# A change to a kernel

A Trainium2 kernel in raw Bass for eight cores. Each change is traced through the code before it is run; then its result is given, and at the end why.

## The inputs

From the reference program:

~~~python
kernel_name = 'mk_seq_preln_d1_jaxref_2048_332231'
def setup_inputs(seed: int = 0):
    np.random.seed(seed)
    _w = jnp.asarray
    def _L0_attn_setup():
        import jax, jax.numpy as jnp
        import numpy as np
        B, S, QD = (2, 4096, 2048)
        H, D = (32, 64)
        INNER = H * D
        key = jax.random.key(seed)
        ks = jax.random.split(key, 6)
        scale = 1.0 / np.sqrt(QD)
        return {'hidden_states': jax.random.normal(ks[0], (B, S, QD), dtype=jnp.float32), 'Wq': jax.random.normal(ks[1], (QD, INNER), dtype=jnp.float32) * scale, 'Wk': jax.random.normal(ks[2], (QD, INNER), dtype=jnp.float32) * scale, 'Wv': jax.random.normal(ks[3], (QD, INNER), dtype=jnp.float32) * scale, 'Wo': jax.random.normal(ks[4], (INNER, QD), dtype=jnp.float32) * (1.0 / np.sqrt(INNER)), 'bo': jax.random.normal(ks[5], (QD,), dtype=jnp.float32) * 0.01}
    _L0_attn_in = _L0_attn_setup()
    def _L0_ffn_setup():
        import jax, jax.numpy as jnp
        import numpy as np
        E, TOP_K, D, H = (8, 2, 2048, 1408)
        B, S = (2, 2048)
        key = jax.random.key(seed)
        ks = jax.random.split(key, 8)
        x = jax.random.normal(ks[0], (B, S, D), dtype=jnp.float32)
        gate_w = jax.random.normal(ks[1], (E, D), dtype=jnp.float32) * (1.0 / np.sqrt(D))
        gate_b = jax.random.normal(ks[2], (E,), dtype=jnp.float32) * 0.01
        bias = jnp.zeros((E,), dtype=jnp.float32)
        w1 = jax.random.normal(ks[3], (E, H, D), dtype=jnp.float32) * (1.0 / np.sqrt(D))
        b1 = jax.random.normal(ks[4], (E, H), dtype=jnp.float32) * 0.01
        w2 = jax.random.normal(ks[5], (E, D, H), dtype=jnp.float32) * (1.0 / np.sqrt(H))
        b2 = jax.random.normal(ks[6], (E, D), dtype=jnp.float32) * 0.01
        return {'x': x, 'gate_w': gate_w, 'gate_b': gate_b, 'bias': bias, 'w1': w1, 'b1': b1, 'w2': w2, 'b2': b2}
    _L0_ffn_in = _L0_ffn_setup()
    _d = {
        "L0_attn_hidden_states": _L0_attn_in["hidden_states"],
        "L0_attn_Wq": _L0_attn_in["Wq"],
        "L0_attn_Wk": _L0_attn_in["Wk"],
        "L0_attn_Wv": _L0_attn_in["Wv"],
        "L0_attn_Wo": _L0_attn_in["Wo"],
        "L0_attn_bo": _L0_attn_in["bo"],
        "L0_ffn_gate_w": _L0_ffn_in["gate_w"],
        "L0_ffn_gate_b": _L0_ffn_in["gate_b"],
        "L0_ffn_bias": _L0_ffn_in["bias"],
        "L0_ffn_w1": _L0_ffn_in["w1"],
        "L0_ffn_b1": _L0_ffn_in["b1"],
        "L0_ffn_w2": _L0_ffn_in["w2"],
        "L0_ffn_b2": _L0_ffn_in["b2"],
    }
    _x0 = _d["L0_attn_hidden_states"]
    _d["L0_attn_hidden_states"] = jax.random.normal(jax.random.fold_in(jax.random.key(seed), 1), (1, 8192, 2048), dtype=_x0.dtype)
    del _x0
    return _d
~~~

## The kernel

This version passes the check below. Parts that the changes do not touch are left out, as marked.

~~~python
import contextlib
import numpy as np
import ml_dtypes
import concourse.bass as bass
import concourse.mybir as mybir
from concourse.bass_utils import run_bass_kernel_spmd
F32 = mybir.dt.float32
BF16 = mybir.dt.bfloat16
I32 = mybir.dt.int32
U32 = mybir.dt.uint32
AF = mybir.ActivationFunctionType
ALU = mybir.AluOpType
AX = mybir.AxisListType
NCORES = 8
TOK = 1024
NTT = TOK // 128
D = 2048
NDT = D // 128
NPAIR = 16
FF = 1408
NHT = 11
NE = 8
KV_TOK = 8192
NKT = KV_TOK // 128
NG = NKT // 4
NB = 2 * NTT + NE - 1
EPS = 1e-5
FC = [(0, 512), (512, 1024), (1024, 1408)]
HG = [(0, 4), (4, 8), (8, 11)]
FAR = 1000000.0
def build_nc():
    nc = bass.Bass("TRN2", target_bir_lowering=False,
                   dynamic_dma_scratch_size=16384)
    def din(name, shape, dt=F32):
        return nc.dram_tensor(name, shape, dt, kind="ExternalInput").ap()
    def dtmp(name, shape, dt=BF16):
        return nc.dram_tensor(name, shape, dt, kind="Internal").ap()
    xr = din("xr", [KV_TOK, D])
    xt = din("xt", [NKT, 128, D])
# ... lines 40 to 52 left out
    cf32 = din("cf32", [128, 162])
    out = nc.dram_tensor("out", [TOK, D], F32, kind="ExternalOutput").ap()
# ... lines 55 to 60 left out
    xnt = dtmp("xnt", [128, NDT, TOK])
    xn2 = dtmp("xn2", [TOK, D])
    meand = dtmp("meand", [NG, 512], F32)
    rstdd = dtmp("rstdd", [2, 512], F32)
    RW = nc.alloc_sbuf_tensor("RW", [128, 65536], BF16)
    RX = nc.alloc_sbuf_tensor("RX", [128, 16384], BF16)
    RM = nc.alloc_sbuf_tensor("RM", [128, 10272], F32)
    RB = nc.alloc_sbuf_tensor("RB", [128, 1024], F32)
    cb = nc.alloc_sbuf_tensor("cb", [128, 512], BF16)
    cf = nc.alloc_sbuf_tensor("cf", [128, 162], F32)
    gw = nc.alloc_sbuf_tensor("gw", [128, NDT * NE], BF16)
    mv = nc.alloc_sbuf_tensor("mv", [128, 2 * NKT], F32)
    rstd = nc.alloc_sbuf_tensor("rstd", [128, NKT], F32)
    st = nc.alloc_sbuf_tensor("st", [128, 24], F32)
    ve = nc.alloc_sbuf_tensor("ve", [128, 8], F32)
    sd = nc.alloc_sbuf_tensor("sd", [128, 8], F32)
    gbb = nc.alloc_sbuf_tensor("gbb", [128, 16], F32)
    PS = nc.alloc_psum_tensor("PS", [128, 4096], F32)
    def bank(b, n=512):
        return PS[:, 512 * b:512 * b + n]
    def bank16(b):
        return PS[:].bitcast(BF16)[:, 1024 * b:1024 * b + 1024]
# ... lines 83 to 85 left out
    ones = cb[:, 384:512]
# ... lines 87 to 90 left out
    rm16 = RM[:].bitcast(BF16)
    def wspace(s, n=8192):
        return RW[:, 8192 * s:8192 * s + n]
    def xc_slot(n):
        return RX[:, 2048 * (n % 8):2048 * (n % 8) + 2048]
    def row_slot(r):
        return RM[:, 1024 * (r % 3):1024 * (r % 3) + 1024]
    def xt_slot(r):
        return RM[:, 3072 + 1024 * (r % 3):3072 + 1024 * (r % 3) + 1024]
    def k_slot(q, t):
        o = 12288 + 512 * (4 * (q % 2) + t)
        return rm16[:, o:o + 512]
    def v_slot(q, t):
        o = 12288 + 4096 + 520 * (4 * (q % 2) + t)
        return rm16[:, o:o + 520]
    v_all = rm16[:, 16384:16384 + 4160]
    def bc(i):
        return RB[:, 512 * i:512 * i + 512]
    def xnT(dt):
        return RW[:, 1024 * dt:1024 * dt + 1024]
    def wq_pair(p):
        return RW[:, 16384 + 2048 * p:16384 + 2048 * p + 2048]
    def wo_pair(p):
        o = 49152 + 2048 * p if p < 8 else 16384 + 2048 * (p - 8)
        return RW[:, o:o + 2048]
    def attnT(p):
        return RX[:, 1024 * p:1024 * p + 1024]
    def x1_tile(t):
        if t < 2:
            return RM[:, 2048 * t:2048 * t + 2048]
        rwf = RW[:].bitcast(F32)
        if t < 6:
            return rwf[:, 2048 * (t - 2):2048 * (t - 2) + 2048]
        return rwf[:, 16384 + 2048 * (t - 6):16384 + 2048 * (t - 6) + 2048]
# ... lines 125 to 127 left out
    def qT(p):
        return rm16[:, 16384 + 1024 * (p % 2):16384 + 1024 * (p % 2) + 1024]
    dn = RM[:, 9216:10240]
    def xn2_t(t):
        return rm16[:, 12288 + 2048 * (t % 2):12288 + 2048 * (t % 2) + 2048]
    def xn2T_t(t):
        return rm16[:, 16384 + 2048 * (t % 2):16384 + 2048 * (t % 2) + 2048]
# ... lines 135 to 171 left out
    def xg(b):
        return RX[:, 6144 + 2048 * (b % 2):6144 + 2048 * (b % 2) + 2048]
    def xTb(b):
        return RX[:, 10240 + 2048 * (b % 2):10240 + 2048 * (b % 2) + 2048]
    def ybuf(b):
        return RM[:, 2048 * (b % 2):2048 * (b % 2) + 2048]
# ... lines 178 to 183 left out
    def sem(name):
        return ctx.enter_context(nc.semaphore(name))
    const_in = sem("const_in")
# ... lines 187 to 192 left out
    row_in = [sem("row_in%d" % i) for i in range(3)]
    xt_in = [sem("xt_in%d" % i) for i in range(3)]
    mean_out = sem("mean_out")
    bc_in = [sem("bc_in%d" % i) for i in range(2)]
    xnt_out = sem("xnt_out")
    xnt_in = sem("xnt_in")
# ... lines 199 to 215 left out
    stats_done = sem("stats_done")
    ve_rdy = sem("ve_rdy")
    sd_rdy = sem("sd_rdy")
    rstd_rdy = sem("rstd_rdy")
    sub_done = sem("sub_done")
    proj_mm = sem("proj_mm")
    proj_evac = sem("proj_evac")
# ... lines 223 to 227 left out
    den_rdy = sem("den_rdy")
# ... lines 229 to 262 left out
    NI = NG * 32
    def bc_count(g, i):
        if g < 2:
            return g + 1
        return 2 + (g - i) // 2
    def sync_program(E):
        E.dma_start(out=cb[:], in_=cbf).then_inc(const_in, 16)
        E.dma_start(out=cf[:], in_=cf32).then_inc(const_in, 16)
        E.dma_start(out=gbb[:, 0:NE], in_=gate_b.to_broadcast([128, NE])).then_inc(const_in, 16)
        E.dma_start(out=gbb[:, NE:2 * NE], in_=bias_e.to_broadcast([128, NE])).then_inc(const_in, 16)
        for g in range(NG):
            def xt_piece(r):
                if r >= 3:
                    E.wait_ge(sub_done, r - 2)
                E.dma_start(out=xt_slot(r), in_=xt[r // 2, :, 1024 * (r % 2):1024 * (r % 2) + 1024]
                            ).then_inc(xt_in[r % 3], 16)
            for r in range(8 * g, 8 * g + 8):
                if r >= 3:
                    E.wait_ge(stats_done, r - 2)
                n = r // 2
                E.dma_start(out=row_slot(r), in_=xr[128 * n:128 * n + 128,
                                                    1024 * (r % 2):1024 * (r % 2) + 1024]
                            ).then_inc(row_in[r % 3], 16)
            for r in range(8 * g, 8 * g + 3):
                xt_piece(r)
            E.wait_ge(rstd_rdy, g + 1)
            mcol = mv[:].rearrange("p (n two) -> p n two", two=2)[:, 4 * g:4 * g + 4, 0]
            with nc.allow_non_contiguous_dma(reason="512 means"):
                E.dma_start(out=meand[g].rearrange("(t p) -> p t", p=128),
                            in_=mcol).then_inc(mean_out, 16)
                if g < 2:
                    E.dma_start(out=rstdd[g].rearrange("(t p) -> p t", p=128),
                                in_=rstd[:, 4 * g:4 * g + 4]).then_inc(mean_out, 16)
            E.wait_ge(mean_out, 16 * (2 * (g + 1) if g < 2 else g + 3))
            if 1 <= g < 4:
                E.wait_ge(sub_done, 8 if g == 1 else 16)
            elif g >= 4:
                E.wait_ge(sub_done, 8 * (g - 1))
            i = 0 if g < 2 else g % 2
            E.dma_start(out=bc(i), in_=meand[g:g + 1, :].to_broadcast([128, 512])
                        ).then_inc(bc_in[i], 16)
            if g < 2:
                E.dma_start(out=bc(1), in_=rstdd[g:g + 1, :].to_broadcast([128, 512])
                            ).then_inc(bc_in[1], 16)
            for r in range(8 * g + 3, 8 * g + 8):
                xt_piece(r)
            if g < 2:
                for n in range(4 * g, 4 * g + 4):
                    E.wait_ge(sub_done, 2 * n + 2)
                    E.dma_start(out=xnt[:, :, 128 * n:128 * n + 128],
                                in_=xc_slot(n).rearrange("p (dt k) -> p dt k", dt=NDT)
                                ).then_inc(xnt_out, 16)
        last = 32 * (NG - 1)
        E.wait_ge(xnt_out, 16 * NTT)
        E.wait_ge(proj_mm, last + 8)
        E.dma_start(out=RW[:, 0:16384].rearrange("p (dt k) -> p dt k", dt=NDT),
                    in_=xnt).then_inc(xnt_in, 16)
        E.wait_ge(wq_cast, 16 * 4)
        for s in range(4):
            E.wait_ge(proj_mm, last + 4 * (s + 3))
            E.dma_start(out=wspace(2 + s).rearrange("p (a k) -> p a k", a=4),
                        in_=wqb[4 * s:4 * s + 4].rearrange("a p k -> p a k")
                        ).then_inc(wq_in[s], 16)
        E.wait_ge(wo_cast, 16 * 4)
        E.wait_ge(proj_mm, NI)
        for s in range(2):
            E.dma_start(out=wspace(6 + s).rearrange("p (a k) -> p a k", a=4),
                        in_=wob[512 * s:512 * s + 512, :].rearrange("(a p) k -> p a k", p=128)
                        ).then_inc(wo_in[s], 16)
        E.wait_ge(sub_done, 2 * NKT)
        E.dma_start(out=bo_bc, in_=bo.to_broadcast([128, D])).then_inc(bo_in, 16)
        for t in range(2):
            E.dma_start(out=x1_tile(t), in_=xr[128 * t:128 * t + 128, :]).then_inc(x1_in[t], 16)
        E.wait_ge(q_mm, 8)
        for s in range(2):
# ... lines 338 to 341 left out
        for t in range(2, NTT):
            E.dma_start(out=x1_tile(t), in_=xr[128 * t:128 * t + 128, :]).then_inc(x1_in[t], 16)
        E.wait_ge(we_cast, 16 * 48)
        E.dma_start(out=w1p[2], in_=w1b[2][0:128, :]).then_inc(we_first[2], 16)
        for t in range(NTT - 1):
            E.wait_ge(ln2_nat, t + 1)
            E.dma_start(out=xn2[128 * t:128 * t + 128, :], in_=xn2_t(t)).then_inc(xn2_out[t % 2], 16)
            E.dma_start(out=out[128 * t:128 * t + 128, :], in_=x1_tile(t)).then_inc(out_head if t < 2 else out_init, 16)
        E.wait_ge(wo_mm, 4 * NTT)
        E.dma_start(out=w1p[0], in_=w1b[0][0:128, :]).then_inc(we_first[0], 16)
        t = NTT - 1
        E.wait_ge(ln2_nat, t + 1)
        E.dma_start(out=xn2[128 * t:128 * t + 128, :], in_=xn2_t(t)).then_inc(xn2_out[t % 2], 16)
        E.dma_start(out=w1p[1], in_=w1b[1][0:128, :]).then_inc(we_first[1], 16)
        E.wait_ge(bb_cast, 32)
        E.wait_ge(xb_rdy, NTT)
        E.dma_start(out=b1_bc, in_=b1b[0:1, :].to_broadcast([128, FF])).then_inc(b_first, 16)
        E.dma_start(out=b2_bc, in_=b2b[0:1, :].to_broadcast([128, D])).then_inc(b_first, 16)
        for i in range(3):
            E.dma_start(out=w2p[i], in_=w2b[i][0:128, :]).then_inc(we_first[3 + i], 16)
        E.dma_start(out=out[128 * t:128 * t + 128, :], in_=x1_tile(t)).then_inc(out_init, 16)
# ... lines 363 to 365 left out
    def gpsimd_program(E):
# ... lines 367 to 373 left out
        E.dma_start(out=gw[:], in_=gwt).then_inc(gw_in, 16)
        E.dma_start(out=b1b, in_=b1).then_inc(bb_cast, 16)
        E.dma_start(out=b2b, in_=b2).then_inc(bb_cast, 16)
        m = 0
        def pace():
            E.wait_ge(proj_mm, 32 + (15 * m) // 2)
# ... lines 380 to 408 left out
        def gather(b):
            E.indirect_dma_start(
                out=xg(b), out_offset=None, in_=xn2,
                in_offset=bass.IndirectOffsetOnAxis(ap=idx[:, b:b + 1], axis=0),
                bounds_check=last_tok, oob_is_err=False).then_inc(xg_in[b % 2], 16)
        def load(dst, table, ix, b, bound, s):
            E.indirect_dma_start(
                out=dst, out_offset=None, in_=table,
                in_offset=bass.IndirectOffsetOnAxis(ap=ix[:, b:b + 1], axis=0),
                bounds_check=bound, oob_is_err=False).then_inc(s, 16)
# ... lines 419 to 421 left out
        for b in range(NB):
# ... lines 423 to 431 left out
            if b + 2 < NB:
                E.wait_ge(xT_mm, 2 * b + 4 if b + 1 < NB else 0)
                gather(b + 2)
            E.wait_ge(yt_done, 4 * b + 4)
            if b + 1 < NB:
                load(b2_bc, b2b, bidx, b + 1, last_exp, b2_in)
            if b == 0:
                E.wait_ge(out_head, 16 * 2)
                E.wait_ge(out_init, 16 * (NTT - 2))
            else:
                E.wait_ge(y_out, 16 * b)
# ... lines 443 to 447 left out
    def vector_program(E):
        done = [0]
        def step(ins):
            ins.then_inc(dve_self, 1)
            done[0] += 1
            E.wait_ge(dve_self, done[0])
        def stats_group(g):
            for t in range(4):
                n = 4 * g + t
                for h in range(2):
                    r = 2 * n + h
                    E.wait_ge(row_in[r % 3], 16 * (r // 3 + 1))
                    E.bn_stats(st[:, 12 * h:12 * h + 6], row_slot(r)[:, 0:512])
                    E.bn_stats(st[:, 12 * h + 6:12 * h + 12],
                               row_slot(r)[:, 512:1024]).then_inc(stats_done, 1)
                E.wait_ge(stats_done, 2 * n + 2)
                step(E.bn_aggr(mv[:, 2 * n:2 * n + 2], st[:, 0:24]))
            var = mv[:].rearrange("p (n two) -> p n two", two=2)[:, 4 * g:4 * g + 4, 1]
            E.tensor_scalar_add(ve[:, 0:4], var, EPS).then_inc(ve_rdy, 1)
            E.wait_ge(sd_rdy, g + 1)
            E.reciprocal(rstd[:, 4 * g:4 * g + 4], sd[:, 0:4]).then_inc(rstd_rdy, 1)
        def sub_group(g):
            if g >= 2:
                E.wait_ge(proj_mm, 32 * (g - 1))
            i = 0 if g < 2 else g % 2
            E.wait_ge(bc_in[i], 16 * bc_count(g, i))
            if g < 2:
                E.wait_ge(bc_in[1], 16 * bc_count(g, 1))
            for t in range(4):
                n = 4 * g + t
                mean = bc(i)[:, 128 * t:128 * t + 128].unsqueeze(1).to_broadcast([128, 8, 128])
                for h in range(2):
                    r = 2 * n + h
                    E.wait_ge(xt_in[r % 3], 16 * (r // 3 + 1))
                    src = xt_slot(r).rearrange("p (dt k) -> p dt k", dt=8)
                    dst = xc_slot(n)[:, 1024 * h:1024 * h + 1024].rearrange(
                        "p (dt k) -> p dt k", dt=8)
                    if g < 2:
                        rs = bc(1)[:, 128 * t:128 * t + 128].unsqueeze(1).to_broadcast(
                            [128, 8, 128])
                        step(E.tensor_tensor(src, src, mean, ALU.subtract))
                        E.tensor_tensor(dst, src, rs, ALU.mult).then_inc(sub_done, 1)
                    else:
                        E.tensor_tensor(dst, src, mean, ALU.subtract).then_inc(sub_done, 1)
        E.wait_ge(const_in, 16 * 4)
        step(E.tensor_add(gbb[:, 0:NE], gbb[:, 0:NE], gbb[:, NE:2 * NE]))
        for g in range(NG):
            stats_group(g)
            sub_group(g)
        E.wait_ge(kv_mm, 4 * NG)
        for bk in range(6):
            np_ = 3 if bk < 5 else 1
# ... lines 500 to 504 left out
            E.tensor_tensor(
                ksr[:, 384 * bk:384 * bk + 128 * np_].rearrange("p (a k) -> p a k", k=128),
                mb, acc[:, :, 128:129].to_broadcast([128, np_, 128]),
                ALU.mult).then_inc(kvl_rdy, 1)
        for p in range(NPAIR):
            E.wait_ge(att_mm, p + 1)
            E.tensor_scalar_max(dn, PS[:, 2048:3072], 1e-6).then_inc(den_rdy, 1)
            E.wait_ge(den_inv, p + 1)
            E.tensor_mul(attnT(p), PS[:, 1024:2048], dn).then_inc(att_mul, 1)
        def res_chunk(t, c):
            bk = ((6, 7, 0, 1) if t % 2 == 0 else (2, 3, 4, 5))[c]
            xs = x1_tile(t)[:, 512 * c:512 * c + 512]
            if c == 0:
                E.wait_ge(xb_rdy, t + 1)
            E.wait_ge(wo_mm, 4 * t + c + 1)
            E.tensor_tensor(xs, bank(bk), xs, ALU.add).then_inc(res_add, 1)
            E.wait_ge(res_add, 4 * t + c + 1)
            ins = E.bn_stats(st[:, 6 * c:6 * c + 6], xs)
            if c == 3:
                step(ins)
        def ln2(t):
            step(E.bn_aggr(mv[:, 0:2], st[:, 0:24]))
            E.tensor_scalar_add(ve[:, 4:5], mv[:, 1:2], EPS).then_inc(ln2_ve, 1)
            E.wait_ge(ln2_sd, t + 1)
            if t >= 1:
                E.wait_ge(ln2_nat, t)
            step(E.reciprocal(ve[:, 6:7], sd[:, 4:5]))
            E.scalar_tensor_tensor(ve[:, 7:8], mv[:, 0:1], -1.0, ve[:, 6:7],
                                   ALU.mult, ALU.mult).then_inc(ln2_ab, 1)
        def t2_evac(t):
            a0 = 6 if t % 2 == 0 else 2
            E.wait_ge(t2_mm, 2 * t + 1)
            if t >= 2:
                E.wait_ge(gate_mm, t - 1)
            E.tensor_copy(xn2T_t(t)[:, 0:1024], bank16(a0)).then_inc(t2_dve, 1)
# ... lines 540 to 625 left out
        def xT_out(b):
            for h in range(2):
                E.wait_ge(xT_mm, 2 * b + h + 1)
                if b >= 2:
                    E.wait_ge(w1_mm, 3 * (b - 1))
                E.tensor_copy(xTb(b)[:, 1024 * h:1024 * h + 1024], bank16(h)).then_inc(xT_evac, 1)
        xT_out(0)
        for b in range(NB):
            def bias(c):
                a, z = FC[c]
                if c == 0 and b == 0:
                    E.wait_ge(b_first, 32)
                elif c == 0:
                    E.wait_ge(b1_in, 16 * b)
                E.wait_ge(w1_mm, 3 * b + c + 1)
                if b >= 1:
                    E.wait_ge(silu_done, 3 * (b - 1) + c + 1)
                E.tensor_tensor(zb[:, a:z], bank(c, z - a), b1_bc[:, a:z],
                                ALU.add).then_inc(zb_done, 1)
            def hT_out(c):
                a, z = FC[c]
                E.wait_ge(hT_mm, 3 * b + c + 1)
                if b >= 1 and c == 0:
                    E.wait_ge(w2_mm, 3 * b)
                o = 512 * (c % 2)
                E.tensor_copy(hT[:, a:z], bank16(3)[:, o:o + z - a]).then_inc(hT_evac, 1)
# ... lines 652 to 669 left out
    def scalar_program(E):
        done = [0]
        def step(ins):
            ins.then_inc(act_self, 1)
            done[0] += 1
            E.wait_ge(act_self, done[0])
        def root(g):
            E.wait_ge(ve_rdy, g + 1)
            if g >= 1:
                E.wait_ge(rstd_rdy, g)
            E.activation(sd[:, 0:4], ve[:, 0:4], AF.Sqrt).then_inc(sd_rdy, 1)
        E.wait_ge(vones, 1)
        root(0)
        for i in range(NI):
# ... lines 684 to 686 left out
            if i % 32 == 0:
                E.wait_ge(rstd_rdy, g + 1)
            E.wait_ge(proj_mm, i + 1)
            if q >= 2:
                E.wait_ge(kv_mm, q - 1)
            scale = 1.0 if g < 2 else rstd[:, n:n + 1]
            if c % 2 == 0:
                E.activation(k_slot(q, t), bank(6 + i % 2), AF.Relu,
                             scale=scale).then_inc(proj_evac, 1)
            else:
                E.activation(v_slot(q, t).rearrange("p (a k) -> p a k", k=130)[:, :, 0:128],
                             bank(6 + i % 2).rearrange("p (a k) -> p a k", k=128), AF.Identity,
                             scale=scale).then_inc(proj_evac, 1)
            if i % 32 == 11 and g + 1 < NG:
                root(g + 1)
        def q_out(p):
            o = 3072 if p % 2 == 0 else 0
            E.wait_ge(q_mm, p + 1)
            if p >= 2:
                E.wait_ge(att_mm, p - 1)
            E.activation(qT(p), PS[:, o:o + 1024], AF.Relu).then_inc(q_evac, 1)
        def invert(p):
            E.wait_ge(den_rdy, p + 1)
            step(E.activation(dn, dn, AF.Ln))
            E.activation(dn, dn, AF.Exp, scale=-1.0).then_inc(den_inv, 1)
        E.wait_ge(kv_mm, 4 * NG)
        q_out(0)
        for p in range(1, NPAIR):
# ... lines 715 to 717 left out
        def ln2(t):
            E.wait_ge(ln2_ve, t + 1)
            E.activation(sd[:, 4:5], ve[:, 4:5], AF.Sqrt).then_inc(ln2_sd, 1)
            E.wait_ge(ln2_ab, t + 1)
            if t >= 2:
                E.wait_ge(xn2_out[t % 2], 16 * (t // 2))
                E.wait_ge(t2_mm, 2 * (t - 1))
            E.activation(xn2_t(t), x1_tile(t), AF.Identity, bias=ve[:, 7:8],
                         scale=ve[:, 6:7]).then_inc(ln2_nat, 1)
        def t2_evac(t):
            a1 = 7 if t % 2 == 0 else 3
            E.wait_ge(t2_mm, 2 * t + 2)
            if t >= 2:
                E.wait_ge(gate_mm, t - 1)
            E.copy(xn2T_t(t)[:, 1024:2048], bank16(a1)).then_inc(t2_act, 1)
# ... lines 733 to 739 left out
        for b in range(NB):
# ... lines 741 to 745 left out
            E.wait_ge(yt_done, 4 * b + 4)
            E.activation(ybuf(b), ybuf(b), AF.Copy, scale=gslot[:, b:b + 1]).then_inc(y_rdy, 1)
    def tensor_program(E):
        E.wait_ge(const_in, 16 * 4)
        pend = [None]
        def kv_products(q):
            j = q % 4
            E.wait_ge(proj_evac, 4 * (2 * q + 2))
            for t in range(4):
                for a in range(4):
                    p = 4 * j + a
                    o = 512 * (p // 3) + 129 * (p % 3)
                    ins = E.matmul(PS[:, o:o + 129], k_slot(q, t)[:, 128 * a:128 * a + 128],
                                   v_slot(q, t)[:, 130 * a:130 * a + 129],
                                   start=(q < 4 and t == 0 and p % 3 == 0),
                                   stop=(q >= 4 * NG - 4 and t == 3), skip_group_check=True)
            ins.then_inc(kv_mm, 1)
        for i in range(NI):
            g, c, t = i // 32, (i // 4) % 8, i % 4
            n = 4 * g + t
            if c == 0:
                E.wait_ge(sub_done, 2 * n + 2)
            if g == 0 and t == 0:
                E.wait_ge(w_in[c], 16)
            if i >= 2:
                E.wait_ge(proj_evac, i - 1)
            for dt in range(NDT):
                ins = E.matmul(bank(6 + i % 2), xc_slot(n)[:, 128 * dt:128 * dt + 128],
                               wspace(c)[:, 512 * dt:512 * dt + 512],
                               start=(dt == 0), stop=(dt == NDT - 1))
            ins.then_inc(proj_mm, 1)
            if c % 2 == 0 and t == 0 and i > 0:
                kv_products(i // 8 - 1)
        kv_products(4 * NG - 1)
        def q_proj(p):
            o = 6 if p % 2 == 0 else 0
            if p == 0:
                E.wait_ge(proj_evac, NI)
                E.wait_ge(xnt_in, 16)
            if p == 1:
                E.wait_ge(kvl_rdy, 2)
            if p % 4 == 0:
                E.wait_ge(wq_in[p // 4], 16)
            if p >= 2:
                E.wait_ge(q_evac, p - 1)
            for dt in range(NDT):
                for c in range(2):
                    ins = E.matmul(bank(o + c), wq_pair(p)[:, 128 * dt:128 * dt + 128],
                                   xnT(dt)[:, 512 * c:512 * c + 512],
                                   start=(dt == 0), stop=(dt == NDT - 1))
            ins.then_inc(q_mm, 1)
        def attend(p):
            E.wait_ge(q_evac, p + 1)
            if p == 0:
                E.wait_ge(kvl_rdy, 6)
            else:
                E.wait_ge(att_mul, p)
            for c in range(2):
                E.matmul(bank(4 + c), ksr[:, 128 * p:128 * p + 128],
                         qT(p)[:, 512 * c:512 * c + 512], start=True, stop=True)
            for c in range(2):
                ins = E.matmul(bank(2 + c), kvl[:, 128 * p:128 * p + 128],
                               qT(p)[:, 512 * c:512 * c + 512], start=True, stop=True)
            ins.then_inc(att_mm, 1)
# ... lines 810 to 814 left out
        def out_proj(t, c):
# ... lines 816 to 818 left out
            if t >= 2:
                E.wait_ge(res_add, 4 * (t - 2) + c + 1)
                if c < 2:
                    E.wait_ge(t2_dve if c == 0 else t2_act, t - 1)
                if c == 2:
                    E.wait_ge(gate_rd, t - 1)
# ... lines 825 to 833 left out
        def transpose2(t):
            a0 = 6 if t % 2 == 0 else 2
            E.wait_ge(ln2_nat, t + 1)
            E.wait_ge(res_add, 4 * t + 2)
            for h in range(2):
                for u in range(8):
                    d0 = 1024 * h + 128 * u
                    ins = E.transpose(bank16(a0 + h)[:, 128 * u:128 * u + 128],
                                      xn2_t(t)[:, d0:d0 + 128], ident)
                ins.then_inc(t2_mm, 1)
        def gate(t):
            a2 = 0 if t % 2 == 0 else 4
            E.wait_ge(t2_dve, t + 1)
            E.wait_ge(t2_act, t + 1)
            E.wait_ge(res_add, 4 * t + 3)
            if t == 0:
                E.wait_ge(gw_in, 16)
            for dt in range(NDT):
                ins = E.matmul(bank(a2, NE), xn2T_t(t)[:, 128 * dt:128 * dt + 128],
                               gw[:, 8 * dt:8 * dt + 8], start=(dt == 0), stop=(dt == NDT - 1))
            ins.then_inc(gate_mm, 1)
# ... lines 855 to 865 left out
        E.matmul(bank(0, 64), ltri, mk, start=True, stop=False, skip_group_check=True)
# ... lines 867 to 878 left out
        def xT(b):
            E.wait_ge(xg_in[b % 2], 16 * (b // 2 + 1))
            if b == 0:
                E.wait_ge(rank_rd, 1)
            else:
                E.wait_ge(zb_done, 3 * (b - 1) + 2)
            for h in range(2):
                for u in range(8):
                    d0 = 1024 * h + 128 * u
                    ins = E.transpose(bank16(h)[:, 128 * u:128 * u + 128],
                                      xg(b)[:, d0:d0 + 128], ident)
                ins.then_inc(xT_mm, 1)
# ... lines 891 to 907 left out
            def h_turn(c):
                a, z = FC[c]
                E.wait_ge(silu_done, 3 * b + c + 1)
                if b >= 1 or c >= 1:
                    E.wait_ge(hT_evac, 3 * b + c)
                o = 512 * (c % 2)
                for u in range((z - a) // 128):
                    ins = E.transpose(bank16(3)[:, o + 128 * u:o + 128 * u + 128],
                                      hrow[:, a + 128 * u:a + 128 * u + 128], ident)
                ins.then_inc(hT_mm, 1)
# ... lines 918 to 946 left out
        def _(E):
            sync_program(E)
        @block.gpsimd
        def _(E):
            gpsimd_program(E)
        @block.vector
        def _(E):
            vector_program(E)
        @block.scalar
        def _(E):
            scalar_program(E)
        @block.tensor
        def _(E):
            tensor_program(E)
    return nc
_NC_CACHE = []
def kernel(L0_attn_hidden_states, L0_attn_Wq, L0_attn_Wk, L0_attn_Wv,
           L0_attn_Wo, L0_attn_bo, L0_ffn_gate_w, L0_ffn_gate_b, L0_ffn_bias,
           L0_ffn_w1, L0_ffn_b1, L0_ffn_w2, L0_ffn_b2):
    def f32(a):
        return np.asarray(a, dtype=np.float32)
    def flat(a):
        return np.ascontiguousarray(a)
    x = f32(L0_attn_hidden_states).reshape(KV_TOK, D)
    def by_chunk(w):
        return flat(w.reshape(NDT, 128, 4, 512).transpose(2, 1, 0, 3).reshape(4, 128, NDT * 512))
# ... lines 973 to 984 left out
    cf32 = np.zeros((128, 162), dtype=np.float32)
# ... lines 986 to 989 left out
    if not _NC_CACHE:
# ... lines 991 to 1005 left out
    for c in range(NCORES):
        own = np.concatenate([x[TOK * c:TOK * c + TOK], x[:TOK * c], x[TOK * c + TOK:]], axis=0)
        m = dict(common)
        m["xr"] = own
# ... lines 1010 to 1016 left out
~~~

## The check

Each version is built for the chip and then run in the instruction-level simulator with its race detector on. The run must end, and the outputs must be finite and agree with the reference within bounds. A version can fail by a data race, a semaphore race, a deadlock, NaN or inf, wrong values, a read of memory that it has not written, or a refusal by the build. The simulator fills memory that was never written with NaN and refuses most reads of bytes that still belong to an earlier tile.

## Change 1, to the kernel above

~~~diff
--- before.py
+++ after.py
@@ -35,7 +35,7 @@
         return nc.dram_tensor(name, shape, dt, kind="ExternalInput").ap()
     def dtmp(name, shape, dt=BF16):
         return nc.dram_tensor(name, shape, dt, kind="Internal").ap()
-    xr = din("xr", [KV_TOK, D])
+    xr = din("xr", [TOK, D])
     xt = din("xt", [NKT, 128, D])
     wk = din("wk", [4, 128, NDT * 512])
     wv = din("wv", [4, 128, NDT * 512])
@@ -58,10 +58,8 @@
     w2b = [dtmp("w2b_%d" % g, [NE * 128, (b - a) * D]) for g, (a, b) in enumerate(HG)]
     b1b = dtmp("b1b", [NE, FF])
     b2b = dtmp("b2b", [NE, D])
-    xnt = dtmp("xnt", [128, NDT, TOK])
+    xct = dtmp("xct", [NTT, 128, D])
     xn2 = dtmp("xn2", [TOK, D])
-    meand = dtmp("meand", [NG, 512], F32)
-    rstdd = dtmp("rstdd", [2, 512], F32)
     RW = nc.alloc_sbuf_tensor("RW", [128, 65536], BF16)
     RX = nc.alloc_sbuf_tensor("RX", [128, 16384], BF16)
     RM = nc.alloc_sbuf_tensor("RM", [128, 10272], F32)
@@ -69,7 +67,8 @@
     cb = nc.alloc_sbuf_tensor("cb", [128, 512], BF16)
     cf = nc.alloc_sbuf_tensor("cf", [128, 162], F32)
     gw = nc.alloc_sbuf_tensor("gw", [128, NDT * NE], BF16)
-    mv = nc.alloc_sbuf_tensor("mv", [128, 2 * NKT], F32)
+    std = nc.alloc_sbuf_tensor("std", [128, NKT], F32)
+    mv = nc.alloc_sbuf_tensor("mv", [128, 2], F32)
     rstd = nc.alloc_sbuf_tensor("rstd", [128, NKT], F32)
     st = nc.alloc_sbuf_tensor("st", [128, 24], F32)
     ve = nc.alloc_sbuf_tensor("ve", [128, 8], F32)
@@ -88,15 +87,23 @@
     pcol = cf[:, 128:129]
     pcol1 = cf[:, 129:130]
     ttrow = cf[:, 130:146]
+    eps_c = cf[:, 146:147]
+    teps_c = cf[:, 147:148]
     rm16 = RM[:].bitcast(BF16)
     def wspace(s, n=8192):
         return RW[:, 8192 * s:8192 * s + n]
     def xc_slot(n):
         return RX[:, 2048 * (n % 8):2048 * (n % 8) + 2048]
-    def row_slot(r):
-        return RM[:, 1024 * (r % 3):1024 * (r % 3) + 1024]
-    def xt_slot(r):
-        return RM[:, 3072 + 1024 * (r % 3):3072 + 1024 * (r % 3) + 1024]
+    def xt_slot(n):
+        return RM[:, 2048 * (n % 2):2048 * (n % 2) + 2048]
+    def mean_bc(n):
+        return RM[:, 4096 + 128 * (n % 2):4096 + 128 * (n % 2) + 128]
+    xsum = RM[:, 4352:4480]
+    qsum = RM[:, 4480:4608]
+    def xpart(k):
+        return rm16[:, 9216 + 128 * k:9216 + 128 * k + 128]
+    def qpart(k):
+        return rm16[:, 9600 + 128 * k:9600 + 128 * k + 128]
     def k_slot(q, t):
         o = 12288 + 512 * (4 * (q % 2) + t)
         return rm16[:, o:o + 512]
@@ -104,10 +111,10 @@
         o = 12288 + 4096 + 520 * (4 * (q % 2) + t)
         return rm16[:, o:o + 520]
     v_all = rm16[:, 16384:16384 + 4160]
-    def bc(i):
-        return RB[:, 512 * i:512 * i + 512]
-    def xnT(dt):
-        return RW[:, 1024 * dt:1024 * dt + 1024]
+    thr = RB[:, 0:1024]
+    def xcT(dt, c):
+        return RW[:, 0:16384].rearrange("p (t k) -> p t k", t=NTT)[
+            :, 4 * c:4 * c + 4, 128 * dt:128 * dt + 128]
     def wq_pair(p):
         return RW[:, 16384 + 2048 * p:16384 + 2048 * p + 2048]
     def wo_pair(p):
@@ -190,12 +197,9 @@
     wq_cast = sem("wq_cast")
     wo_cast = sem("wo_cast")
     we_cast = sem("we_cast")
-    row_in = [sem("row_in%d" % i) for i in range(3)]
-    xt_in = [sem("xt_in%d" % i) for i in range(3)]
-    mean_out = sem("mean_out")
-    bc_in = [sem("bc_in%d" % i) for i in range(2)]
-    xnt_out = sem("xnt_out")
-    xnt_in = sem("xnt_in")
+    xt_in = [sem("xt_in%d" % i) for i in range(2)]
+    xct_out = sem("xct_out")
+    xct_in = sem("xct_in")
     wq_in = [sem("wq_in%d" % i) for i in range(4)]
     wo_in = [sem("wo_in%d" % i) for i in range(4)]
     bo_in = sem("bo_in")
@@ -213,13 +217,16 @@
     dve_self = sem("dve_self")
     act_self = sem("act_self")
     vones = sem("vones")
-    stats_done = sem("stats_done")
-    ve_rdy = sem("ve_rdy")
-    sd_rdy = sem("sd_rdy")
+    xpart_rdy = sem("xpart_rdy")
+    qpart_rdy = sem("qpart_rdy")
+    sum_mm = sem("sum_mm")
+    sub_done = sem("sub_done")
+    xc_rdy = sem("xc_rdy")
+    sq_done = sem("sq_done")
+    sq_red = sem("sq_red")
     rstd_rdy = sem("rstd_rdy")
-    sub_done = sem("sub_done")
     proj_mm = sem("proj_mm")
-    proj_evac = sem("proj_evac")
+    bank_evac = sem("bank_evac")
     kv_mm = sem("kv_mm")
     kvl_rdy = sem("kvl_rdy")
     q_mm = sem("q_mm")
@@ -261,62 +268,40 @@
     yt_done = sem("yt_done")
     y_rdy = sem("y_rdy")
     NI = NG * 32
-    def bc_count(g, i):
-        if g < 2:
-            return g + 1
-        return 2 + (g - i) // 2
+    sums_before = [(0, None), (1, 0)]
+    sums_after = {0: (2, 1), 1: (3, 2), 2: (None, 3),
+                  8: (4, None), 12: (5, 4), 16: (6, 5), 24: (7, 6)}
+    for g in range(1, NG):
+        for j in range(4):
+            n = 4 * (g + 1) + j
+            if n <= NKT:
+                sums_after[32 * g + 8 * j] = (n if n < NKT else None, n - 1)
+    sums_at = sorted(sums_after)
+    def turn(i):
+        return i + len(sums_before) + sum(1 for k in sums_at if k < i)
+    mean_use, std_use = {}, {}
+    for k, (m, v) in enumerate(sums_before):
+        mean_use[m], std_use[v] = k + 1, k + 1
+    for i in sums_at:
+        m, v = sums_after[i]
+        mean_use[m], std_use[v] = turn(i) + 2, turn(i) + 2
     def sync_program(E):
         E.dma_start(out=cb[:], in_=cbf).then_inc(const_in, 16)
         E.dma_start(out=cf[:], in_=cf32).then_inc(const_in, 16)
         E.dma_start(out=gbb[:, 0:NE], in_=gate_b.to_broadcast([128, NE])).then_inc(const_in, 16)
         E.dma_start(out=gbb[:, NE:2 * NE], in_=bias_e.to_broadcast([128, NE])).then_inc(const_in, 16)
-        for g in range(NG):
-            def xt_piece(r):
-                if r >= 3:
-                    E.wait_ge(sub_done, r - 2)
-                E.dma_start(out=xt_slot(r), in_=xt[r // 2, :, 1024 * (r % 2):1024 * (r % 2) + 1024]
-                            ).then_inc(xt_in[r % 3], 16)
-            for r in range(8 * g, 8 * g + 8):
-                if r >= 3:
-                    E.wait_ge(stats_done, r - 2)
-                n = r // 2
-                E.dma_start(out=row_slot(r), in_=xr[128 * n:128 * n + 128,
-                                                    1024 * (r % 2):1024 * (r % 2) + 1024]
-                            ).then_inc(row_in[r % 3], 16)
-            for r in range(8 * g, 8 * g + 3):
-                xt_piece(r)
-            E.wait_ge(rstd_rdy, g + 1)
-            mcol = mv[:].rearrange("p (n two) -> p n two", two=2)[:, 4 * g:4 * g + 4, 0]
-            with nc.allow_non_contiguous_dma(reason="512 means"):
-                E.dma_start(out=meand[g].rearrange("(t p) -> p t", p=128),
-                            in_=mcol).then_inc(mean_out, 16)
-                if g < 2:
-                    E.dma_start(out=rstdd[g].rearrange("(t p) -> p t", p=128),
-                                in_=rstd[:, 4 * g:4 * g + 4]).then_inc(mean_out, 16)
-            E.wait_ge(mean_out, 16 * (2 * (g + 1) if g < 2 else g + 3))
-            if 1 <= g < 4:
-                E.wait_ge(sub_done, 8 if g == 1 else 16)
-            elif g >= 4:
-                E.wait_ge(sub_done, 8 * (g - 1))
-            i = 0 if g < 2 else g % 2
-            E.dma_start(out=bc(i), in_=meand[g:g + 1, :].to_broadcast([128, 512])
-                        ).then_inc(bc_in[i], 16)
-            if g < 2:
-                E.dma_start(out=bc(1), in_=rstdd[g:g + 1, :].to_broadcast([128, 512])
-                            ).then_inc(bc_in[1], 16)
-            for r in range(8 * g + 3, 8 * g + 8):
-                xt_piece(r)
-            if g < 2:
-                for n in range(4 * g, 4 * g + 4):
-                    E.wait_ge(sub_done, 2 * n + 2)
-                    E.dma_start(out=xnt[:, :, 128 * n:128 * n + 128],
-                                in_=xc_slot(n).rearrange("p (dt k) -> p dt k", dt=NDT)
-                                ).then_inc(xnt_out, 16)
+        for n in range(NKT):
+            if n >= 2:
+                if n - 2 < NTT:
+                    E.wait_ge(xc_rdy, 2 * (n - 2) + 2)
+                    E.dma_start(out=xct[n - 2], in_=xc_slot(n - 2)).then_inc(xct_out, 16)
+                E.wait_ge(sq_red, n - 1)
+            E.dma_start(out=xt_slot(n), in_=xt[n]).then_inc(xt_in[n % 2], 16)
         last = 32 * (NG - 1)
-        E.wait_ge(xnt_out, 16 * NTT)
+        E.wait_ge(xct_out, 16 * NTT)
         E.wait_ge(proj_mm, last + 8)
-        E.dma_start(out=RW[:, 0:16384].rearrange("p (dt k) -> p dt k", dt=NDT),
-                    in_=xnt).then_inc(xnt_in, 16)
+        E.dma_start(out=RW[:, 0:16384].rearrange("p (t k) -> p t k", t=NTT),
+                    in_=xct.rearrange("t p k -> p t k")).then_inc(xct_in, 16)
         E.wait_ge(wq_cast, 16 * 4)
         for s in range(4):
             E.wait_ge(proj_mm, last + 4 * (s + 3))
@@ -329,7 +314,8 @@
             E.dma_start(out=wspace(6 + s).rearrange("p (a k) -> p a k", a=4),
                         in_=wob[512 * s:512 * s + 512, :].rearrange("(a p) k -> p a k", p=128)
                         ).then_inc(wo_in[s], 16)
-        E.wait_ge(sub_done, 2 * NKT)
+        E.wait_ge(sq_red, NKT)
+        E.wait_ge(rstd_rdy, NKT)
         E.dma_start(out=bo_bc, in_=bo.to_broadcast([128, D])).then_inc(bo_in, 16)
         for t in range(2):
             E.dma_start(out=x1_tile(t), in_=xr[128 * t:128 * t + 128, :]).then_inc(x1_in[t], 16)
@@ -451,49 +437,36 @@
             ins.then_inc(dve_self, 1)
             done[0] += 1
             E.wait_ge(dve_self, done[0])
-        def stats_group(g):
-            for t in range(4):
-                n = 4 * g + t
-                for h in range(2):
-                    r = 2 * n + h
-                    E.wait_ge(row_in[r % 3], 16 * (r // 3 + 1))
-                    E.bn_stats(st[:, 12 * h:12 * h + 6], row_slot(r)[:, 0:512])
-                    E.bn_stats(st[:, 12 * h + 6:12 * h + 12],
-                               row_slot(r)[:, 512:1024]).then_inc(stats_done, 1)
-                E.wait_ge(stats_done, 2 * n + 2)
-                step(E.bn_aggr(mv[:, 2 * n:2 * n + 2], st[:, 0:24]))
-            var = mv[:].rearrange("p (n two) -> p n two", two=2)[:, 4 * g:4 * g + 4, 1]
-            E.tensor_scalar_add(ve[:, 0:4], var, EPS).then_inc(ve_rdy, 1)
-            E.wait_ge(sd_rdy, g + 1)
-            E.reciprocal(rstd[:, 4 * g:4 * g + 4], sd[:, 0:4]).then_inc(rstd_rdy, 1)
-        def sub_group(g):
-            if g >= 2:
-                E.wait_ge(proj_mm, 32 * (g - 1))
-            i = 0 if g < 2 else g % 2
-            E.wait_ge(bc_in[i], 16 * bc_count(g, i))
-            if g < 2:
-                E.wait_ge(bc_in[1], 16 * bc_count(g, 1))
-            for t in range(4):
-                n = 4 * g + t
-                mean = bc(i)[:, 128 * t:128 * t + 128].unsqueeze(1).to_broadcast([128, 8, 128])
-                for h in range(2):
-                    r = 2 * n + h
-                    E.wait_ge(xt_in[r % 3], 16 * (r // 3 + 1))
-                    src = xt_slot(r).rearrange("p (dt k) -> p dt k", dt=8)
-                    dst = xc_slot(n)[:, 1024 * h:1024 * h + 1024].rearrange(
-                        "p (dt k) -> p dt k", dt=8)
-                    if g < 2:
-                        rs = bc(1)[:, 128 * t:128 * t + 128].unsqueeze(1).to_broadcast(
-                            [128, 8, 128])
-                        step(E.tensor_tensor(src, src, mean, ALU.subtract))
-                        E.tensor_tensor(dst, src, rs, ALU.mult).then_inc(sub_done, 1)
-                    else:
-                        E.tensor_tensor(dst, src, mean, ALU.subtract).then_inc(sub_done, 1)
+        def in_parts(total, part, rdy):
+            step(E.tensor_copy(part(0), total))
+            step(E.tensor_sub(total, total, part(0)))
+            step(E.tensor_copy(part(1), total))
+            step(E.tensor_sub(total, total, part(1)))
+            E.tensor_copy(part(2), total).then_inc(rdy, 1)
+        def sum_x(n):
+            E.wait_ge(xt_in[n % 2], 16 * (n // 2 + 1))
+            step(E.reduce_sum(xsum, xt_slot(n).rearrange("p (dt k) -> p k dt", dt=NDT), axis=AX.X))
+            in_parts(xsum, xpart, xpart_rdy)
         E.wait_ge(const_in, 16 * 4)
         step(E.tensor_add(gbb[:, 0:NE], gbb[:, 0:NE], gbb[:, NE:2 * NE]))
-        for g in range(NG):
-            stats_group(g)
-            sub_group(g)
+        sum_x(0)
+        for n in range(NKT):
+            E.wait_ge(bank_evac, mean_use[n])
+            xv = xt_slot(n).rearrange("p (dt k) -> p dt k", dt=NDT)
+            E.tensor_tensor(xv, xv, mean_bc(n).unsqueeze(1).to_broadcast([128, NDT, 128]),
+                            ALU.subtract).then_inc(sub_done, 1)
+            if n >= 1:
+                E.wait_ge(bank_evac, std_use[n - 1])
+                E.reciprocal(rstd[:, n - 1:n], std[:, n - 1:n]).then_inc(rstd_rdy, 1)
+            if n + 1 < NKT:
+                sum_x(n + 1)
+            E.wait_ge(sq_done, 2 * n + 2)
+            ins = E.reduce_sum(qsum, xt_slot(n).rearrange("p (dt k) -> p k dt", dt=NDT), axis=AX.X)
+            ins.then_inc(sq_red, 1)
+            E.wait_ge(sq_red, n + 1)
+            in_parts(qsum, qpart, qpart_rdy)
+        E.wait_ge(bank_evac, std_use[NKT - 1])
+        E.reciprocal(rstd[:, NKT - 1:NKT], std[:, NKT - 1:NKT]).then_inc(rstd_rdy, 1)
         E.wait_ge(kv_mm, 4 * NG)
         for bk in range(6):
             np_ = 3 if bk < 5 else 1
@@ -508,7 +481,7 @@
                 ALU.mult).then_inc(kvl_rdy, 1)
         for p in range(NPAIR):
             E.wait_ge(att_mm, p + 1)
-            E.tensor_scalar_max(dn, PS[:, 2048:3072], 1e-6).then_inc(den_rdy, 1)
+            E.tensor_tensor(dn, PS[:, 2048:3072], thr, ALU.max).then_inc(den_rdy, 1)
             E.wait_ge(den_inv, p + 1)
             E.tensor_mul(attnT(p), PS[:, 1024:2048], dn).then_inc(att_mul, 1)
         def res_chunk(t, c):
@@ -673,32 +646,71 @@
             ins.then_inc(act_self, 1)
             done[0] += 1
             E.wait_ge(act_self, done[0])
-        def root(g):
-            E.wait_ge(ve_rdy, g + 1)
-            if g >= 1:
-                E.wait_ge(rstd_rdy, g)
-            E.activation(sd[:, 0:4], ve[:, 0:4], AF.Sqrt).then_inc(sd_rdy, 1)
+        uses = [0]
+        def sums_out(m, v):
+            bk = 6 + uses[0] % 2
+            uses[0] += 1
+            E.wait_ge(sum_mm, sums[0] + 1)
+            sums[0] += 1
+            if m is not None:
+                ins = E.activation(mean_bc(m), bank(bk, 128), AF.Copy, scale=1.0 / D)
+            if v is not None:
+                ins = E.activation(std[:, v:v + 1], bank(bk)[:, 128:129], AF.Sqrt, bias=eps_c,
+                                   scale=1.0 / D)
+                if v < NTT:
+                    ins = E.activation(thr[:, 128 * v:128 * v + 128], bank(bk)[:, 256:384],
+                                       AF.Sqrt, bias=teps_c, scale=1e-12 / D)
+            ins.then_inc(bank_evac, 1)
+        def centred(n, h):
+            if h == 0:
+                E.wait_ge(sub_done, n + 1)
+                if n == NTT:
+                    E.wait_ge(xct_out, 16 * NTT)
+            E.copy(xc_slot(n)[:, 1024 * h:1024 * h + 1024],
+                   xt_slot(n)[:, 1024 * h:1024 * h + 1024]).then_inc(xc_rdy, 1)
+        def squared(n, h):
+            E.wait_ge(xc_rdy, 2 * n + 2)
+            sl = xt_slot(n)[:, 1024 * h:1024 * h + 1024]
+            E.activation(sl, sl, AF.Square).then_inc(sq_done, 1)
+        E.wait_ge(const_in, 16 * 4)
         E.wait_ge(vones, 1)
-        root(0)
+        sums = [0]
+        for m, v in sums_before:
+            sums_out(m, v)
+            for h in range(2):
+                centred(m, h)
+            for h in range(2):
+                squared(m, h)
         for i in range(NI):
             g, c, t = i // 32, (i // 4) % 8, i % 4
             n = 4 * g + t
             q = 4 * g + c // 2
-            if i % 32 == 0:
-                E.wait_ge(rstd_rdy, g + 1)
+            bk = 6 + uses[0] % 2
+            uses[0] += 1
+            if c == 0:
+                E.wait_ge(rstd_rdy, n + 1)
             E.wait_ge(proj_mm, i + 1)
             if q >= 2:
                 E.wait_ge(kv_mm, q - 1)
-            scale = 1.0 if g < 2 else rstd[:, n:n + 1]
             if c % 2 == 0:
-                E.activation(k_slot(q, t), bank(6 + i % 2), AF.Relu,
-                             scale=scale).then_inc(proj_evac, 1)
+                E.activation(k_slot(q, t), bank(bk), AF.Relu,
+                             scale=rstd[:, n:n + 1]).then_inc(bank_evac, 1)
             else:
                 E.activation(v_slot(q, t).rearrange("p (a k) -> p a k", k=130)[:, :, 0:128],
-                             bank(6 + i % 2).rearrange("p (a k) -> p a k", k=128), AF.Identity,
-                             scale=scale).then_inc(proj_evac, 1)
-            if i % 32 == 11 and g + 1 < NG:
-                root(g + 1)
+                             bank(bk).rearrange("p (a k) -> p a k", k=128), AF.Identity,
+                             scale=rstd[:, n:n + 1]).then_inc(bank_evac, 1)
+            if i in sums_after:
+                m, v = sums_after[i]
+                sums_out(m, v)
+                if m is not None and i < 8:
+                    for h in range(2):
+                        centred(m, h)
+                    for h in range(2):
+                        squared(m, h)
+            for d, part in ((2, centred), (3, centred), (4, squared), (5, squared)):
+                m = sums_after[i - d][0] if i - d >= 8 and i - d in sums_after else None
+                if m is not None:
+                    part(m, d % 2)
         def q_out(p):
             o = 3072 if p % 2 == 0 else 0
             E.wait_ge(q_mm, p + 1)
@@ -750,7 +762,7 @@
         pend = [None]
         def kv_products(q):
             j = q % 4
-            E.wait_ge(proj_evac, 4 * (2 * q + 2))
+            E.wait_ge(bank_evac, turn(8 * q + 7) + 1)
             for t in range(4):
                 for a in range(4):
                     p = 4 * j + a
@@ -760,28 +772,57 @@
                                    start=(q < 4 and t == 0 and p % 3 == 0),
                                    stop=(q >= 4 * NG - 4 and t == 3), skip_group_check=True)
             ins.then_inc(kv_mm, 1)
+        uses = [0]
+        def sums(m, v):
+            bk = 6 + uses[0] % 2
+            if uses[0] >= 2:
+                E.wait_ge(bank_evac, uses[0] - 1)
+            uses[0] += 1
+            if m is not None:
+                E.wait_ge(xpart_rdy, m + 1)
+                for k in range(3):
+                    ins = E.matmul(bank(bk, 128), ones, xpart(k), start=(k == 0), stop=(k == 2),
+                                   skip_group_check=True)
+            if v is not None:
+                E.wait_ge(qpart_rdy, v + 1)
+                for k in range(3):
+                    ins = E.matmul(bank(bk)[:, 128:129], qpart(k), ones[:, 0:1],
+                                   start=(m is None and k == 0), stop=(k == 2),
+                                   skip_group_check=True)
+                if v < NTT:
+                    for k in range(3):
+                        ins = E.matmul(bank(bk)[:, 256:384], ones, qpart(k), start=False,
+                                       stop=(k == 2), skip_group_check=True)
+            ins.then_inc(sum_mm, 1)
+        for m, v in sums_before:
+            sums(m, v)
         for i in range(NI):
             g, c, t = i // 32, (i // 4) % 8, i % 4
             n = 4 * g + t
             if c == 0:
-                E.wait_ge(sub_done, 2 * n + 2)
+                E.wait_ge(xc_rdy, 2 * n + 2)
             if g == 0 and t == 0:
                 E.wait_ge(w_in[c], 16)
-            if i >= 2:
-                E.wait_ge(proj_evac, i - 1)
+            bk = 6 + uses[0] % 2
+            if uses[0] >= 2:
+                E.wait_ge(bank_evac, uses[0] - 1)
+            uses[0] += 1
             for dt in range(NDT):
-                ins = E.matmul(bank(6 + i % 2), xc_slot(n)[:, 128 * dt:128 * dt + 128],
+                ins = E.matmul(bank(bk), xc_slot(n)[:, 128 * dt:128 * dt + 128],
                                wspace(c)[:, 512 * dt:512 * dt + 512],
                                start=(dt == 0), stop=(dt == NDT - 1))
             ins.then_inc(proj_mm, 1)
             if c % 2 == 0 and t == 0 and i > 0:
                 kv_products(i // 8 - 1)
+            if i in sums_after:
+                m, v = sums_after[i]
+                sums(m, v)
         kv_products(4 * NG - 1)
         def q_proj(p):
             o = 6 if p % 2 == 0 else 0
             if p == 0:
-                E.wait_ge(proj_evac, NI)
-                E.wait_ge(xnt_in, 16)
+                E.wait_ge(bank_evac, turn(NI))
+                E.wait_ge(xct_in, 16)
             if p == 1:
                 E.wait_ge(kvl_rdy, 2)
             if p % 4 == 0:
@@ -791,7 +832,7 @@
             for dt in range(NDT):
                 for c in range(2):
                     ins = E.matmul(bank(o + c), wq_pair(p)[:, 128 * dt:128 * dt + 128],
-                                   xnT(dt)[:, 512 * c:512 * c + 512],
+                                   xcT(dt, c),
                                    start=(dt == 0), stop=(dt == NDT - 1))
             ins.then_inc(q_mm, 1)
         def attend(p):
@@ -987,6 +1028,8 @@
     cf32[:, 128] = np.arange(128)
     cf32[:, 129] = np.arange(128) + 1
     cf32[:, 130:146] = np.arange(16) % 8
+    cf32[:, 146] = EPS
+    cf32[:, 147] = 1e-12 * EPS
     if not _NC_CACHE:
         _NC_CACHE.append(build_nc())
     nc = _NC_CACHE[0]
@@ -1006,7 +1049,7 @@
     for c in range(NCORES):
         own = np.concatenate([x[TOK * c:TOK * c + TOK], x[:TOK * c], x[TOK * c + TOK:]], axis=0)
         m = dict(common)
-        m["xr"] = own
+        m["xr"] = flat(own[:TOK])
         m["xt"] = flat(own.reshape(NKT, 128, NDT, 128).transpose(0, 3, 2, 1)
                        .reshape(NKT, 128, D))
         in_maps.append(m)
~~~

### Trace

1. The diff, hunk by hunk.
- `xr` shrinks to `[TOK, D]`. `xnt`, `meand` and `rstdd` go and `xct [8,128,2048]` comes.
- SBUF: new `std [128,64]`, `mv` cut to `[128,2]`, and constants `eps_c`, `teps_c` in `cf` columns 146 and 147.
- RM is recut: `xt_slot` is two slots of 2048 words, `mean_bc` two slots at 4096, `xsum`/`qsum` at 4352 and 4480, `xpart`/`qpart` bf16 at 9216 and 9600. `thr` takes RB, and `xcT` is a 3-D view of RW.
- Semaphores: row, mean, bc, xnt, stats, ve, sd and proj_evac go. `xct_out`, `xct_in`, `xpart_rdy`, `qpart_rdy`, `sum_mm`, `xc_rdy`, `sq_done`, `sq_red` and `bank_evac` come.
- Schedule tables `sums_before`, `sums_after`, `turn`, `mean_use`, `std_use` are added.
- Sync streams `xt` tiles, spills `xct` and reloads it into RW.
- Vector: sums, subtract, reciprocal, and square sums split in three bf16 parts; `thr` replaces the 1e-6 floor.
- Scalar: `sums_out`, `centred`, `squared`, and evacuations scaled by `rstd`.
- Tensor: `sums` matmuls share banks 6 and 7 with the projections; `q_proj` uses `xcT`.
- Host: two constants and a shorter `xr`.

2. RM layout. `xt_slot` covers words 0 to 4095, `mean_bc` 4096 to 4351, `xsum` 4352 to 4479, `qsum` 4480 to 4607. `xpart(0)` at bf16 9216 is word 4608; three parts of 64 words end at 4800. `qpart(0)` at bf16 9600 is word 4800 and ends at 4992. `k_slot` begins at bf16 12288, word 6144. The pieces are disjoint.

3. Schedule tables. `sums_after` starts with keys 0, 1, 2, 8, 12, 16, 24, then 32, 40 and so on. `turn(i)` is i + 2 + the number of keys below i. So turn(0)=2, turn(1)=4, turn(2)=6, turn(3)=8, turn(8)=13.
- `mean_use`: n=0 gives 1, n=1 gives 2, n=2 gives turn(0)+2=4, n=3 gives turn(1)+2=6, n=4 gives turn(8)+2=15.
- `std_use`: v=0 gives 2, v=1 gives 4, v=2 gives 6, v=3 gives turn(2)+2=8, v=4 gives turn(12)+2=turn 18 plus 2, that is 20.
- At the end, g=14, j=3 gives key 472 with (63, 62), and g=15, j=0 gives key 480 with (None, 63). Every mean and every std has a turn.

4. Banks 6 and 7. Do the two engines agree on the bank? Both keep `uses`, starting at 0 and advanced once per sum and once per projection in the same order; `bk = 6 + uses[0] % 2` matches. The tensor side waits `bank_evac, uses[0] - 1`, so use 2 needs one evacuation, which frees bank 6. That closes the reuse.

5. Flags inside a sum. The mean matmul has `start=(k == 0)`, clearing the bank's bits; the column at 128 and the block at 256 follow with `start=False` and overwrite on clear bits, as the Trainium skill's PSUM page states for disjoint columns after one `first_mm`. With m None, `start=(m is None and k == 0)` does the clearing. Nothing accumulates onto stale data.

6. First trips, Vector against Scalar. Vector: `sum_x(0)` makes xpart_rdy 1. Tensor sums (0, None); Scalar writes `mean_bc(0)`, bank_evac 1. Vector n=0 subtracts, `sum_x(1)` gives xpart_rdy 2. Scalar `centred(0)`, `squared(0)` give sq_done 2; Vector gives sq_red 1, qpart_rdy 1. Tensor sums (1, 0), evacuation 2. Scalar centres and squares tile 1.
Vector n=1 waits bank_evac 2, subtracts, then `reciprocal` of std 0 gives rstd_rdy 1. Tile 2's load needs `sq_red, 1`, which stands. The end gives qpart_rdy 2.

7. Trips i=0 to 2. Scalar i=0 waits rstd_rdy 1, evacuation 3; sums (2, 1) need xpart_rdy 3 and qpart_rdy 2, both from Vector n=1; evacuation 4. Vector n=2 waits 4 and makes rstd_rdy 2. Scalar i=1 waits rstd_rdy 2, evacuation 5; sums (3, 2) need qpart_rdy 3, given by Vector n=2 after `sq_done` 6; evacuation 6. Vector n=3 waits 6 and makes rstd_rdy 3. Scalar i=2 waits rstd_rdy 3, evacuation 7; sums (None, 3) need qpart_rdy 4, from Vector n=3 after sq_done 8 (`squared(3)` was issued after i=1). Evacuation 8: std 3 is written.

8. Trip i=3. Here g=0, c=0, t=3, n=3, and Scalar executes `if c == 0: E.wait_ge(rstd_rdy, n + 1)`, which asks for 4. Who raises rstd_rdy to 4? Inside the loop the increment is `E.reciprocal(rstd[:, n - 1:n], std[:, n - 1:n]).then_inc(rstd_rdy, 1)` with n=4. It stands behind the head of that trip: `E.wait_ge(bank_evac, mean_use[n])`, asking for 15.
At this point bank_evac is 8: two sums before, projections 0, 1, 2, and sums after 0, 1, 2. The next increment is Scalar's own evacuation of projection 3, behind its wait. Vector therefore cannot reach the reciprocal of std 3, although std 3 is ready at 8.

9. Can another path break it? `bank_evac` is raised only by Scalar's `sums_out` and projection evacuations, in program order. `rstd_rdy` is otherwise raised only after the tile loop, for tile 63. Mean 4 comes from `8: (4, None)`, which Scalar meets after projections 3 to 8. Tensor does projections 3 and 4 and stops for bank_evac at use 10, needing 9. Sync has loaded tile 4 (sq_red 3) and tile 5 (sq_red 4), then waits sq_red 5. The cycle is Scalar on rstd_rdy 4, Vector on bank_evac 15; no timing avoids it.

10. The later tiles do not share it. For g=1, tile 7 has std at key 32 with mean 8, so Vector's trip n=8 waits for the same turn, and Scalar needs rstd_rdy 8 only at i=35. Tile 63 has its reciprocal after the loop. Only the split of (None, 3) from (4, None) puts the mean wait ahead of an earlier need.

11. Other places, up to the stop. `xpart` is rewritten only after `mean_use[n]`, when its matmuls have been evacuated; `qpart` only after `std_use[n - 1]`. `squared` waits `xc_rdy` 2n+2 before overwriting `xt_slot`. `mean_bc(2)` is written after `sub_done` 1 was seen. The `in_parts` chain is stepped. No earlier race appears. `xcT(dt, c)` gives a [128, 4, 128] moving operand against a 512-column output, 512 elements on both sides; the Trainium skill does not say whether the builder compares shapes. Lines left out in scalar_program, gpsimd_program, sync_program and kernel cannot remove the cycle, because both waits and the complete Vector tile loop are printed.

12. Weighing. The cycle of step 8 is certain on every schedule and comes before the fourth projection is evacuated. A builder refusal over `xcT` or over an unseen use of a removed name is only a possibility. The forecast is a hang: Scalar waits for rstd_rdy 4 while Vector waits for bank_evac 15 with the count at 8.

Verdict before the run: it deadlocks (chance of passing: 3 in 100).

### Result

The version deadlocked.

~~~text
DeadlockException: Deadlock detected!
simulate(): machine quiescent with 5 timeline(s) still parked — deadlock:
  Core 0: DVE waits for ACT, ACT waits for DVE.
  Core 0: DVE is stuck at I-1012 (EventSemaphore, just before kernel.py:456): bank_evac (Sem169) is 8 and must be >= 15. ACT I-3922 (Activation, kernel.py:696) would add 1, but comes 2 instructions after I-3920, where ACT is stuck; 569 more instructions would add to it.
  Core 0: ACT is stuck at I-3920 (EventSemaphore, just before kernel.py:696): rstd_rdy (Sem167) is 3 and must be >= 4. DVE I-1015 (Reciprocal, kernel.py:460) would add 1, but comes 3 instructions after I-1012, where DVE is stuck; 60 more instructions would add to it.
  Core 0: PL is stuck at I-282 (EventSemaphore, just before kernel.py:368): proj_mm (Sem168) is 5 and must be >= 32. PE I-6687 (Matmult, kernel.py:811) would add 1, but comes 16 instructions after I-6671, where PE is stuck; 506 more instructions would add to it.
  Core 0: PE is stuck at I-6671 (EventSemaphore, just before kernel.py:811): bank_evac (Sem169) is 8 and must be >= 9. ACT I-3922 (Activation, kernel.py:696) would add 1, but comes 2 instructions after I-3920, where ACT is stuck; 569 more instructions would add to it.
  Core 0: SP is stuck at I-68 (EventSemaphore, just before kernel.py:297): xc_rdy (Sem164) is 8 and must be >= 10. ACT I-3940 (TensorCopy, kernel.py:669) would add 1, but comes 20 instructions after I-3920, where ACT is stuck; 119 more instructions would add to it.
~~~

## Trying a fix

Step 8 found it: DVE wants bank_evac 15 with 8 reached, and its reciprocal for ACT's rstd_rdy 4 comes later. The repair puts reciprocals first. Behind it, `sums_out(5, 4)` at i=12 precedes `squared(4, h)` at i=12 and 13; key 16 repeats the slip. Keys move six apart.

~~~diff
--- before.py
+++ after.py
@@ -271,5 +271,5 @@
     sums_before = [(0, None), (1, 0)]
     sums_after = {0: (2, 1), 1: (3, 2), 2: (None, 3),
-                  8: (4, None), 12: (5, 4), 16: (6, 5), 24: (7, 6)}
+                  8: (4, None), 14: (5, 4), 20: (6, 5), 26: (7, 6)}
     for g in range(1, NG):
         for j in range(4):
@@ -452,11 +452,11 @@
         sum_x(0)
         for n in range(NKT):
+            if n >= 1:
+                E.wait_ge(bank_evac, std_use[n - 1])
+                E.reciprocal(rstd[:, n - 1:n], std[:, n - 1:n]).then_inc(rstd_rdy, 1)
             E.wait_ge(bank_evac, mean_use[n])
             xv = xt_slot(n).rearrange("p (dt k) -> p dt k", dt=NDT)
             E.tensor_tensor(xv, xv, mean_bc(n).unsqueeze(1).to_broadcast([128, NDT, 128]),
                             ALU.subtract).then_inc(sub_done, 1)
-            if n >= 1:
-                E.wait_ge(bank_evac, std_use[n - 1])
-                E.reciprocal(rstd[:, n - 1:n], std[:, n - 1:n]).then_inc(rstd_rdy, 1)
             if n + 1 < NKT:
                 sum_x(n + 1)
~~~

The reciprocal of std 3 now needs only bank_evac 8. Squares of tiles 4, 5, 6 and 7 end at i=13, 19, 25 and 31, ahead of keys 14, 20, 26 and 32, and `turn` recomputes every count. The parts buffers keep their waits. The remaining risk is in phases that the deadlock hid: the `xcT` products, `thr`, numerical bounds and left-out lines. None shows a fault, so passing is likely. Chance of passing: 80 in 100.

The patched version passed the check.

The pass bears out both edits together: all waits now end. It does not show which edit alone was needed, and the patched version was not run on a chip. The patch cures the fault; the reordered reciprocal adds no wait. What it gives up is that the sums for tiles 5 to 7 take later turns, keys 14, 20 and 26. In the later groups the keys are spaced eight projections apart, so the squares are already ahead and need no mending.

## Why change 1 failed

An in-order engine must not hold an increment behind a wait that can be satisfied only by what another engine issues after its own wait for that increment. Here Vector's reciprocal of std 3, which would bring `rstd_rdy` to 4, stood behind its wait for `bank_evac` 15, and Scalar's further evacuations stood behind its wait for `rstd_rdy` 4. Before the change `stats_group(g)` finished its reciprocal ahead of every wait in `sub_group(g)`.

The same rule applies on Scalar for the keys, which were not run separately. A sum with a square part at key k may be awaited only after both squares of its tile are issued, and from tile 4 on these follow the tile's mean by four and five projections. Keys 8 and 12 stand four apart, and so do 12 and 16, so `sums_out` comes ahead of the squares it depends on. A distance of six is enough.

These are real engine waits, so a chip would hang as well.

The trace in hindsight. Step 8 decided it, and the numbers recount.

Step 9 is false where Sync "then waits sq_red 5". For tile 6 the loop first meets `E.wait_ge(xc_rdy, 2 * (n - 2) + 2)`, so it waits for `xc_rdy` 10, as the message prints.

Step 10's claim about the mean wait holds, but the trace missed the further hangs at keys 12 and 16.

The run that deadlocked settles step 11's doubt in that the build accepted the `xcT` shape. The pass of the patched version adds that the products through it, and `thr`, give values within the bounds.

To carry over. When a software-pipelined schedule hands one engine's results out at hand-written turns, check for each turn that the producer's increment is not queued behind the wait for a later turn which the waiting engine can reach only after it has had that increment, and that its inputs are issued before it on the engine that waits.
